# A change to a kernel

A Trainium2 kernel in raw Bass. Each change is traced through the code before it is run; then its result is given, and at the end why.

## The inputs

From the reference program:

~~~python
kernel_name = 'mk_vit_tower_postln_d1_tok_img768_r4_0e045a'
~~~

The reference program's inputs, by name, type and shape:

~~~text
x: float32 [64, 3, 224, 224]
L0_tok_W: float32 [192, 768]
L0_attn_log_slope: float32 [12]
L0_attn_Wq: float32 [192, 192]
L0_attn_Wk: float32 [192, 192]
L0_attn_Wv: float32 [192, 192]
L0_attn_Wo: float32 [192, 192]
L0_attn_Wg1: float32 [192, 16]
L0_attn_Wg2: float32 [16, 192]
L0_attn_ln_w: float32 [192]
L0_attn_ln_b: float32 [192]
L0_ffn_slots: float32 [64, 192]
L0_ffn_scale: float32 [64]
L0_ffn_fc1_weight: float32 [64, 192, 768]
L0_ffn_fc1_bias: float32 [64, 768]
L0_ffn_fc2_weight: float32 [64, 768, 192]
L0_ffn_fc2_bias: float32 [64, 192]
L0_ffn_norm_weight: float32 [192]
~~~

## The kernel

This version passes the check below. Parts that the changes do not touch are left out, as marked.

~~~python
from contextlib import ExitStack
import concourse.bass as bass
from concourse import mybir
F32 = mybir.dt.float32
F32R = mybir.dt.float32r
ALU = mybir.AluOpType
ACT = mybir.ActivationFunctionType
AX = mybir.AxisListType.X
NB, C_IN, IMG, PATCH = 64, 3, 224, 16
GRID = IMG // PATCH
TOK = GRID * GRID
T = TOK // 2
PT = 2 * TOK
NP = NB // 2
D = 192
KP = PATCH * PATCH * C_IN // 128
G = D // 2
# ... lines 18 to 23 stand in the diff
FJ = F // 128
NU = S // 2
RING = 6
# ... lines 27 to 34 stand in the diff
UH = HG // 2
# ... lines 36 to 42 stand in the diff
    y2_dram = nc.dram_tensor("y2_dram", [S, 2, NP, D], F32, kind="Internal").ap()
    y2_rows = y2_dram.rearrange("(u s) a p d -> u (s a p) d", s=2)
    out_v = out.rearrange("b t d -> (b t) d").rearrange("(p x m) d -> p m x d", x=4, m=T)
    with ExitStack() as ctx:
        def sb(name, shape):
            return ctx.enter_context(nc.sbuf_tensor(name, shape, F32))
# ... lines 49 to 55 stand in the diff
        assert region_at % 32 == 0, region_at
        fence = sb("fence", [128, REGION])
        def placer(at):
            at = [at]
            def place(name, shape, dtype=F32):
                size = 4
                for n in shape[1:]:
                    size *= n
                t = nc.alloc_sbuf_tensor_at(name, shape, dtype, offset=at[0])
                at[0] += -(-size // 32) * 32
                assert at[0] <= region_at + 4 * fence.shape[1], (name, at[0] - region_at)
                return t
            return place
        place = placer(region_at)
# ... lines 70 to 76 stand in the diff
        kh, kl = place("kh", [G, 2, PT], F32R), place("kl", [G, 2, PT], F32R)
        qT, ql = place("qT", [G, 2, PT]), place("ql", [G, 2, PT])
        qh = place("qh", [G, 2, PT], F32R)
        qmh, qml = place("qmh", [G, 2, HG, PT], F32R), place("qml", [G, 2, HG, PT], F32R)
        qd = place("qd", [G, 2, 2, T])
# ... lines 82 to 95 stand in the diff
        w1v, w2v = [], []
        for n in range(RING):
# ... lines 98 to 102 left out
        ybuf = place("ybuf", [G + 1, 2, 2, 2, NB])
        place = placer(region_at)
        y2r = place("y2r", [128, NP, D])
        place = placer(region_at + REST * 4 * (4 * F + 2 * FJ * D))
# ... lines 107 to 116 left out
        wo = sb("wo", [G, 2, D])
        slT = sb("slT", [G, 2, S])
        mask = sb("mask", [G, HG])
        slope, rslope = sb("slope", [T, H]), sb("rslope", [G, 2])
# ... lines 121 to 123 left out
        lnw, lnb, nw = sb("lnw", [T, D]), sb("lnb", [T, D]), sb("nw", [T, D])
        slst = sb("slst", [S, 4])
# ... lines 126 to 129 left out
        expo = sb("expo", [128, 4, 4])
        ve = sb("ve", [128, 3 + DEEP, 4])
        Ls, Es, Dn = sb("Ls", [128, TOK]), sb("Es", [128, TOK]), sb("Dn", [128, TOK])
        lmx, lneg, lsum, lrec = (sb(n, [128, 1]) for n in ("lmx", "lneg", "lsum", "lrec"))
        DT = sb("DT", [T, 2, 128])
        Lc, Ec, Cn = (sb(n, [T, 4, S]) for n in ("Lc", "Ec", "Cn"))
        cmx, csum, crec = (sb(n, [T, 4]) for n in ("cmx", "csum", "crec"))
        ysb = sb("ysb", [128, D])
        warm = sb("warm", [1, 2])
# ... lines 139 to 148 stand in the diff
        xh_rdy, xl_rdy = sem("xh_rdy"), sem("xl_rdy")
        hTh_rdy, hTl_rdy = sem("hTh_rdy"), sem("hTl_rdy")
        k_mm, k_sb = sem("k_mm"), sem("k_sb")
        kh_rdy, kl_rdy = sem("kh_rdy"), sem("kl_rdy")
# ... lines 153 to 161 stand in the diff
        pv_mm, og_sb = sem("pv_mm"), sem("og_sb")
        wo_mm = sem("wo_mm")
        mv1_rdy, rstd1_rdy = sem("mv1_rdy"), sem("rstd1_rdy")
        t1_rdy, t2_rdy = sem("t1_rdy"), sem("t2_rdy")
# ... lines 166 to 172 left out
        lg_mm, Ls_rdy, lmx_rdy, lneg_rdy = (sem(n) for n in ("lg_mm", "Ls_rdy", "lmx_rdy", "lneg_rdy"))
# ... lines 174 to 177 left out
        y_mm, y_sb, yT_mm, yT_sb = sem("y_mm"), sem("y_sb"), sem("yT_mm"), sem("yT_sb")
        cb_mm, cb_sb, comb_stored = sem("cb_mm"), sem("cb_sb"), sem("comb_stored")
        w_loaded = [sem(f"w_loaded{n}") for n in range(RING)]
        ybuf_rdy, fc1_mm, gelu_rdy = sem("ybuf_rdy"), sem("fc1_mm"), sem("gelu_rdy")
# ... lines 182 to 207 left out
        def phase3(eng, step):
            for n in range(DEEP):
                step(n, n, 0)
            with eng.Fori(1, NP // DEEP) as w:
                for n in range(DEEP):
                    step(DEEP * w + n, n, w)
        def at_start(w):
            return isinstance(w, int) and w == 0
# ... lines 216 to 230 stand in the diff
                sp.dma_start(w1v[n][0:G + 1], fc1[u]).then_inc(w_loaded[n], 16)
                sp.dma_start(w2v[n][:, :, :, :], fc2[u]).then_inc(w_loaded[n], 16)
            def store_h2(j):
                sp.wait_ge(h2_rdy, 4 * j + 4)
                sp.dma_start(h2_dram[j], h2[:, :, :]).then_inc(h2_stored, 16)
            def store_comb(j):
                sp.wait_ge(cb_sb, j + 1)
                sp.dma_start(comb_dram[j], cst[:, :]).then_inc(comb_stored, 16)
            def load_x(i):
                sp.wait_ge(xl_rdy, KP * i)
                sp.dma_start(x_sb[:, :, :], xT[i]).then_inc(x_loaded, 16)
# ... lines 242 to 254 left out
            sp.wait_ge(hT_mm, 2 * NP)
            load_weights(0, 0)
            sp.wait_ge(g_mm, 2 * NP)
            load_weights(1, 1)
            store_h2(NP - 2)
            sp.wait_ge(sc_mm, 4 * UNITS * NP)
            load_weights(2, 2)
            store_comb(NP - 3)
            sp.wait_ge(qd_rdy, 2 * NP)
# ... lines 264 to 266 left out
            sp.wait_ge(pv_mm, 4 * NP)
            sp.wait_ge(og_sb, 2 * NP)
# ... lines 269 to 271 left out
            def load_comb(p, n):
                sp.dma_start(cbuf[:, n], comb_dram[p]).then_inc(cbuf_loaded[n], 16)
            def load_h2(p, n):
                sp.dma_start(h2r[:, n], h2_dram[p]).then_inc(h2r_loaded[n], 16)
            def slot_step(u, n, more):
                sp.wait_ge(y2st_rdy, u + 1)
                sp.dma_start(y2_rows[u], y2st[:, n % 2, :]).then_inc(y2_stored[n % 2], 16)
# ... lines 279 to 285 left out
            sp.wait_ge(h2_stored, 16 * NP)
            sp.wait_ge(comb_stored, 16 * NP)
# ... lines 288 to 292 left out
            for par in range(2):
                sp.wait_ge(y2_stored[par], 16 * NU // 2)
            for n in range(DEEP):
                c = slice(n * NP // DEEP, (n + 1) * NP // DEEP)
                for a in range(2):
                    sp.dma_start(y2r[64 * a:64 * a + 64, c, :], y2_dram[:, a, c, :]).then_inc(y2r_loaded[n], 16)
            with sp.Fori(0, NP // DEEP - 1) as w:
                for n in range(DEEP):
                    p = DEEP * w + n
                    sp.wait_ge(cmb_mm, p + 1)
                    load_comb(p + DEEP, n)
                    sp.wait_ge(res_rdy, p + 1)
                    load_h2(p + DEEP, n)
            for n in range(DEEP):
                sp.wait_ge(out_stored[n], 16 * (NP // DEEP))
        @block.gpsimd
        def _(pool):
# ... lines 310 to 317 left out
            pool.wait_ge(ident_st, 1)
            pool.affine_select(out=ident[:, :], in_=ident[:, :], compare_op=ALU.not_equal, fill=1.0, base=0,
                               pattern=[[-1, 128]], channel_multiplier=1).then_inc(ident_st, 1)
            pool.wait_ge(mask_st, 1)
            pool.affine_select(out=mask[:, :], in_=mask[:, :], compare_op=ALU.is_ge, fill=0.0, base=0,
                               pattern=[[-HD, HG]], channel_multiplier=1).then_inc(mask_st, 1)
            pool.wait_ge(mask_st, 2)
            pool.affine_select(out=mask[:, :], in_=mask[:, :], compare_op=ALU.is_ge, fill=0.0, base=HD - 1,
# ... lines 326 to 345 stand in the diff
                if d and not a:
                    dispatch_shift(i - 2)
                if a:
                    pool.wait_ge(qh_rdy, i + 1)
                    pool.tensor_tensor(ql[:, :, :], qT[:, :, :], qh[:, :, :].bitcast(F32), ALU.subtract)\
                        .then_inc(ql_rdy, 1)
# ... lines 352 to 365 stand in the diff
                    dispatch_shift(i - 2)
                if d:
                    dispatch_weights(i - 2)
                if more:
                    split_x(i + 1, range(KP // 2, KP))
# ... lines 371 to 374 left out
            def first_norm(j):
                pool.wait_ge(mv1_rdy, 4 * j + 4)
                pool.tensor_tensor(ve[0:T, 0], mv1[:, :, 1], expo[0:T, 3], ALU.add).then_inc(ve1_rdy, 1)
                pool.wait_ge(ve1_rdy, j + 1)
                pool.tensor_tensor(rstd1[:, :], ve[0:T, 0], expo[0:T, 0], ALU.pow).then_inc(rstd1_rdy, 1)
            def second_norm(j):
                pool.wait_ge(mv2_rdy, 4 * j + 4)
                pool.tensor_tensor(ve[0:T, 1], mv2[:, :, 1], expo[0:T, 3], ALU.add).then_inc(ve2_rdy, 1)
                pool.wait_ge(ve2_rdy, j + 1)
                pool.tensor_tensor(rstd2[:, :], ve[0:T, 1], expo[0:T, 0], ALU.pow).then_inc(rstd2_rdy, 1)
                pool.wait_ge(rstd2_rdy, j + 1)
                pool.tensor_tensor(ms[:, :], mv2[:, :, 1], rstd2[:, :], ALU.mult).then_inc(ms_rdy, 1)
                pool.wait_ge(ms_rdy, 2 * j + 1)
                pool.tensor_tensor(ms[:, :], ms[:, :], rstd2[:, :], ALU.mult).then_inc(ms_rdy, 1)
                pool.wait_ge(ms_rdy, 2 * j + 2)
                pool.tensor_tensor(ve[0:T, 2], ms[:, :], expo[0:T, 3], ALU.add).then_inc(ve3_rdy, 1)
                pool.wait_ge(ve3_rdy, j + 1)
                pool.tensor_tensor(rr[:, :], ve[0:T, 2], expo[0:T, 0], ALU.pow).then_inc(rr_rdy, 1)
            def tokens(j):
                pool.wait_ge(nrm_rdy, j + 1)
                pool.tensor_tensor(invn[:, :], nrm[:, :], expo[0:T, 0], ALU.pow).then_inc(invn_rdy, 1)
# ... lines 396 to 399 left out
            def dispatch_shift(j):
                pool.wait_ge(lmx_rdy, j + 1)
                pool.tensor_tensor(lneg[:, :], lmx[:, :], expo[:, 2, 0:1], ALU.mult).then_inc(lneg_rdy, 1)
            def dispatch_weights(j):
                pool.wait_ge(lrec_rdy, j + 1)
                pool.tensor_tensor(Dn[:, :], Es[:, :], lrec[:, 0:1].to_broadcast([128, TOK]), ALU.mult).then_inc(Dn_rdy, 1)
            def combine_weights(j):
                pool.wait_ge(crec_rdy, j + 1)
                pool.tensor_tensor(Cn[:, :, :], Ec[:, :, :], crec[:, :].unsqueeze(2).to_broadcast([T, 4, S]),
# ... lines 409 to 420 stand in the diff
                pool.tensor_tensor(ve[0:T, 3 + n], mv3[:, n, :, 1], expo[0:T, 3], ALU.add).then_inc(ve4_rdy, 1)
                pool.wait_ge(ve4_rdy, p + 1)
                pool.tensor_tensor(rstd3[:, n], ve[0:T, 3 + n], expo[0:T, 0], ALU.pow).then_inc(rstd3_rdy, 1)
# ... lines 424 to 430 left out
            with pool.Fori(0, NP // DEEP - 1) as w:
# ... lines 432 to 435 left out
                    bias(p + DEEP, n)
            for n in range(DEEP):
# ... lines 438 to 444 stand in the diff
            act.activation(kdec[:, :], slope[:, :], ACT.Exp, scale=left[:, 0:1]).then_inc(tables, 1)
# ... lines 446 to 452 stand in the diff
                act.wait_ge(x_loaded, 16 * i + 16)
                c = slice(k * KP // 2, (k + 1) * KP // 2)
                act.activation(xh[:, c], x_sb[:, c], ACT.Copy).then_inc(xh_rdy, 1)
            for k in range(2):
                round_x(0, k)
            def step(i, a, c, d, d_before, more):
                if a:
                    act.wait_ge(hT_mm, 2 * i + 1)
                    act.activation(hT[:, 0], ps[0:G, 0, 0:PT], ACT.Copy).then_inc(hT_sb, 1)
                    act.wait_ge(hT_sb, 2 * i + 1)
                    act.activation(hTh[:, 0], hT[:, 0], ACT.Copy).then_inc(hTh_rdy, 1)
                if d:
                    act.wait_ge(tokT_mm, i - 1)
                    act.activation(tokT[:, :, :], ps[0:G, 5:7, 0:PT], ACT.Copy).then_inc(tokT_sb, 1)
                if a:
                    act.wait_ge(hT_mm, 2 * i + 2)
# ... lines 469 to 477 stand in the diff
                        act.wait_ge(q_mm, 2 * i + g + 1)
                        act.activation(qT[:, g], ps[0:G, g, 0:PT], ACT.Silu).then_inc(q_sb, 1)
                    act.wait_ge(q_sb, 2 * i + 2)
                    act.activation(qh[:, :, :], qT[:, :, :], ACT.Copy).then_inc(qh_rdy, 1)
                    for g in range(2):
                        act.wait_ge(k_mm, 2 * i + g + 1)
# ... lines 484 to 516 stand in the diff
                act.wait_ge(y_mm, j + 1)
                act.activation(ysb[:, :], ps[:, 7, 0:D], ACT.Copy).then_inc(y_sb, 1)
                if d_before:
                    act.wait_ge(comb_stored, 16 * j)
                act.wait_ge(cb_mm, j + 1)
                act.activation(cst[:, :], ps[:, 4, 0:TOK], ACT.Copy).then_inc(cb_sb, 1)
                act.wait_ge(yT_mm, j + 1)
                for k in range(2):
# ... lines 525 to 532 stand in the diff
            def slot_step(u, n, v):
                act.wait_ge(fc1_mm, u + 1)
# ... lines 535 to 537 left out
            def out_step(p, n, w):
# ... lines 539 to 542 left out
                for t in range(4):
                    act.activation(o_sb[:, n, t], res[:, n, t], ACT.Identity,
                                   bias=nb3[:, n, t:t + 1], scale=rstd3[:, n, t:t + 1]).then_inc(o_rdy, 1)
# ... lines 546 to 549 left out
        def _(dve):
            dve.memset(ident[:, :], 0.0).then_inc(ident_st, 1)
# ... lines 552 to 561 stand in the diff
            dve.wait_ge(sl_st, 3)
            dve.reciprocal(slst[:, 2:3], slst[:, 1:2]).then_inc(sl_st, 1)
# ... lines 564 to 581 stand in the diff
                dve.wait_ge(wo_mm, 2 * j + x + 1)
                for t in (2 * x, 2 * x + 1):
                    dve.bn_stats(st1[:, t, :], ps[0:T, 2 + x, (t % 2) * D:(t % 2) * D + D])
            def first_norm(j, d):
# ... lines 586 to 590 left out
                for t in range(4):
                    dve.wait_ge(mv1_rdy, 4 * j + t + 1)
                    dve.scalar_tensor_tensor(t2[0:T, t], ps[0:T, 2 + t // 2, (t % 2) * D:(t % 2) * D + D],
                                             mv1[:, t, 0:1], lnw[:, :], ALU.subtract, ALU.mult)\
                        .then_inc(t1_rdy, 1)
            def residual(j):
                dve.wait_ge(rstd1_rdy, j + 1)
                for t in range(4):
# ... lines 599 to 604 stand in the diff
                dve.drain()
                for t in range(4):
                    dve.bn_aggr(mv2[:, t, :], st2[:, t, :]).then_inc(mv2_rdy, 1)
            def second_norm(j):
                dve.wait_ge(mv2_rdy, 4 * j + 4)
                dve.wait_ge(rstd2_rdy, j + 1)
                if not (isinstance(j, int) and j == 0):
                    dve.wait_ge(h2_stored, 16 * j)
                for t in range(4):
                    dve.tensor_scalar(h2[0:T, t], t2[0:T, t], mv2[:, t, 0:1], rstd2[:, t:t + 1],
                                      ALU.subtract, ALU.mult).then_inc(h2_rdy, 1)
            def slot_tokens(j, d):
# ... lines 617 to 619 left out
                for t in range(4):
                    dve.wait_ge(h2_rdy, 4 * j + t + 1)
                    dve.scalar_tensor_tensor(xn[0:T, t], h2[0:T, t], rr[:, t:t + 1], nw[:, :],
                                             ALU.mult, ALU.mult).then_inc(xn_rdy, 1)
# ... lines 624 to 629 left out
                dve.tensor_scalar(nrm[:, :], ss[:, :], EPS * EPS, None, ALU.max).then_inc(nrm_rdy, 1)
            def decay(i, k, units=range(UNITS)):
# ... lines 632 to 634 left out
                for u in units:
                    h0 = UNIT[u][0]
                    dve.wait_ge(sc_mm, 4 * UNITS * i + UNITS * k + u + 1)
                    src = ps[0:T, 2 + (UNITS * k + u) % SC_BANKS, 0:UH * T].rearrange("p (h n) -> p h n", h=UH)
                    dst = p_sb[:, k % 2, u].rearrange("p (h n) -> p h n", h=UH)
                    dve.tensor_tensor(dst, src, dec[:, g * HG + h0:g * HG + h0 + UH], ALU.mult).then_inc(p_rdy, 1)
# ... lines 641 to 648 stand in the diff
                dve.scalar_tensor_tensor(og[:, g], gt[:, g], 1.0, ps[0:G, 5 + g, 0:PT],
                                         ALU.add, ALU.mult).then_inc(og_sb, 1)
            def maxima(j):
                dve.wait_ge(Ls_rdy, j + 1)
                dve.reduce_max(lmx[:, :], Ls[:, :], AX).then_inc(lmx_rdy, 1)
                dve.wait_ge(lt_mm, j + 1)
                lt = ps[0:T, 0, 0:256].rearrange("p (x s) -> p x s", s=S)
                dve.reduce_max(cmx[:, :], lt, AX).then_inc(cmx_rdy, 1)
                dve.wait_ge(cmx_rdy, j + 1)
                dve.tensor_tensor(Lc[:, :, :], lt, cmx[:, :].unsqueeze(2).to_broadcast([T, 4, S]),
                                  ALU.subtract).then_inc(Lc_rdy, 1)
# ... lines 660 to 666 left out
            def step(i, a, c, d, d_before, more):
# ... lines 668 to 670 left out
                for g in range(2):
                    if c and g == 0:
                        statistics(i - 1, 0)
                    if a:
                        dve.wait_ge(hTh_rdy, 2 * i + g + 1)
                        dve.tensor_tensor(hTl[:, g], hT[:, g], hTh[:, g].bitcast(F32), ALU.subtract)\
                            .then_inc(hTl_rdy, 1)
                if c:
                    statistics(i - 1, 1)
# ... lines 680 to 689 stand in the diff
                                          ps[0:T, 5 + x, 0:2 * D].rearrange("p (t d) -> p t d", t=2),
                                          lnb[:, :].unsqueeze(1).to_broadcast([T, 2, D]), ALU.add)\
# ... lines 692 to 705 stand in the diff
                                      ps[0:G, 6, 0:4 * G].rearrange("p (x h d) -> p x h d", x=4, h=HG),
                                      mask[:, :].unsqueeze(1).unsqueeze(3).to_broadcast([G, 4, HG, HD]),
                                      ALU.mult).then_inc(s_sb, 1)
# ... lines 709 to 715 left out
                if c:
                    second_norm(i - 1)
# ... lines 718 to 721 left out
                    slot_tokens(i - 1, d)
# ... lines 723 to 728 stand in the diff
                dve.tensor_copy(hgT[:, :, :].rearrange("p (x j) b -> p x (j b)", x=2), ps[:, 2:4, 0:FH])\
# ... lines 730 to 735 left out
            def out_step(p, n, w):
# ... lines 737 to 750 left out
                if not (at_start(w) and n == 0):
                    shift(p - 1, (n - 1) % DEEP)
            def shift(p, n):
                dve.wait_ge(rstd3_rdy, p + 1)
                dve.scalar_tensor_tensor(nb3[:, n], mv3[:, n, :, 0], -1.0, rstd3[:, n],
                                         ALU.mult, ALU.mult).then_inc(nb3_rdy, 1)
            phase3(dve, out_step)
# ... lines 758 to 788 stand in the diff
                    for k in range(2):
                        mm = pe.matmul(ps[0:T, 2 + x, (t % 2) * D:(t % 2) * D + D],
                                       og[0:G, k, t * T:(t + 1) * T], wo[0:G, k], start=(k == 0), stop=(k == 1))
                mm.then_inc(wo_mm, 1)
            def embed(i, g, c):
                if c:
                    pe.wait_ge(g_sb, 2 * i - 1 + g)
                for k in range(KP):
                    if g == 0:
                        pe.wait_ge(xl_rdy, KP * i + k + 1)
                    c = slice(g * G, (g + 1) * G)
                    mm = product(ps[0:G, g, 0:PT], wh[:, k, c], wl[:, k, c], xh[:, k], xl[:, k],
                                 k == 0, k == KP - 1)
                mm.then_inc(hT_mm, 1)
            def scores(i, k, c):
                g, a = ORDER[k]
# ... lines 805 to 810 stand in the diff
                        pe.wait_ge(p_rdy, 4 * UNITS * i + unit - SC_BANKS + 1)
# ... lines 812 to 816 left out
                    n = slice(a * TOK + mt * T, a * TOK + mt * T + T)
                    h = slice(h0, h0 + UH)
                    product(ps[0:T, 2 + unit % SC_BANKS, 0:UH * T].rearrange("p (h n) -> p h n", h=UH),
# ... lines 820 to 825 stand in the diff
                        mm = pe.transpose(ps[0:T, 5, a * D + g * G:a * D + (g + 1) * G],
                                          kT[:, g, a * TOK:a * TOK + T], ident[0:G, 0:G])
# ... lines 828 to 857 left out
            def slot_inputs_turned(j):
# ... lines 859 to 861 left out
                mm.then_inc(yT_mm, 1)
# ... lines 863 to 874 left out
            def logits(j):
# ... lines 876 to 880 left out
                mm.then_inc(lg_mm, 1)
            def logits_turned(j):
                pe.wait_ge(Ls_rdy, j + 1)
# ... lines 884 to 898 left out
            def step(i, a, c, d, d_before, more):
# ... lines 900 to 913 left out
                if a:
# ... lines 915 to 917 left out
                    for t in range(4):
                        for k in range(2):
                            mm = pe.transpose(ps[0:T, 5 + t // 2, (t % 2) * D + k * G:(t % 2) * D + (k + 1) * G],
# ... lines 921 to 934 stand in the diff
                            mm = pe.matmul(ps[0:T, 4 + 3 * (t // 2), (t % 2) * D:(t % 2) * D + D],
# ... lines 936 to 944 stand in the diff
                if d:
                    if a:
                        pe.wait_ge(v_sb, 2 * i + 2)
                    else:
# ... lines 949 to 954 stand in the diff
                    logits_turned(i - 2)
# ... lines 956 to 968 left out
                if d:
                    if not a:
                        pe.wait_ge(cb_sb, i - 2)
                    combine_turned(i - 2)
# ... lines 973 to 978 stand in the diff
                    pe.wait_ge(y2st_rdy, u - 1)
# ... lines 980 to 984 left out
            def slot_step(u, n, v):
                start = isinstance(u, int) and u == 0
                pe.wait_ge(w_loaded[n], 32 * v + 32)
                pe.wait_ge(ybuf_rdy, u + 1)
# ... lines 989 to 1009 left out
            def out_step(p, n, w):
                pe.wait_ge(cbuf_loaded[n], 16 * w + 16)
                pe.wait_ge(y2b_rdy, p + 1)
                if not at_start(w):
                    pe.wait_ge(res_rdy, p + 1 - DEEP)
                for t in range(4):
                    a, k = t // 2, t % 2
                    mm = pe.matmul(ps[0:T, 2 * n + a, k * D:(k + 1) * D],
                                   cbuf[64 * a:64 * a + 64, n, k * T:(k + 1) * T],
# ... lines 1019 to 1025 stand in the diff
    from concourse.bass_utils import run_bass_kernel_spmd
    g = {k: np.asarray(v) for k, v in inputs.items()}
    x = g["x"].reshape(NP, 2, C_IN, GRID, PATCH, GRID, PATCH).transpose(0, 4, 6, 2, 1, 3, 5)
# ... lines 1029 to 1038 stand in the diff
        "ln_w": g["L0_attn_ln_w"],
        "ln_b": g["L0_attn_ln_b"],
        "slots": g["L0_ffn_slots"],
        "scale": g["L0_ffn_scale"].reshape(S, 1),
        "fc1": np.concatenate([
            g["L0_ffn_fc1_weight"].reshape(NU, 2, 2, G, F).transpose(0, 3, 1, 2, 4),
            np.stack([np.zeros((NU, 1, 2, F), np.float32), g["L0_ffn_fc1_bias"].reshape(NU, 1, 2, F)], axis=3),
# ... lines 1046 to 1059 left out
~~~

## The check

Each version is built for the chip and then run in the instruction-level simulator with its race detector on. The run must end, and the outputs must be finite and agree with the reference within bounds. A version can fail by a data race, a semaphore race, a deadlock, NaN or inf, wrong values, a read of memory that it has not written, or a refusal by the build. The simulator fills memory that was never written with NaN and refuses most reads of bytes that still belong to an earlier tile. The race detector takes semaphore waits and drains, with what follows from them, as order. Queue order serves between TensorE's matmuls and transposes, except in the row-tile case below; on another engine it does not order a compute instruction's write after an earlier compute instruction's read, whatever the distance. It also counts as data races, when nothing orders them, two engines on one PSUM bank and 32-partition quadrant, reads included; two matmuls from different row tiles of one tiling mode into one bank and quadrant; and two Pool instructions in which different Q7 cores both read or both write the same 16 partitions, the cores being counted from each operand's start partition. A wait on an engine's compute instruction covers its earlier compute instructions. Most reads of SBUF or PSUM bytes last written under another tensor's name are refused, padding included.

## Change 1, to the kernel above

~~~diff
--- before.py
+++ after.py
@@ -18,6 +18,9 @@
 H = 12
 HD = D // H
 HG = H // 2
+RANK = 16
+ZL, ZT = 32, 64
+ZK = ZT + RANK
 S = 64
 F = 768
 FH = F // 2
@@ -27,8 +30,8 @@
 TURNS, REST = NU // RING, NU % RING
 assert RING % 2 == 0 and REST % 2 == 0
 DEEP = 4
-REGION = 35640
-QM_AT = 4 * (3 * KP * PT + 2 * KP * D + 6 * 2 * D + 9 * 2 * PT)
+REGION = 36240
+QM_AT = 4 * (3 * KP * PT + 2 * KP * D + 2 * 2 * (2 * D + RANK) + 9 * 2 * PT)
 BANK = 512
 EPS = 1e-5
 ORDER = [(0, 0), (0, 1), (1, 0), (1, 1)]
@@ -36,7 +39,7 @@
 UNIT = [(0, 0), (UH, 0), (0, 1), (UH, 1)]
 UNITS = len(UNIT)
 SC_BANKS = 3
-def vit_tower(nc, xT, W, Wqk, Wv, Wo, Wg1T, Wg2, log_slope, row_slope, ln_w, ln_b, slots, scale, fc1, fc2, fc2b,
+def vit_tower(nc, xT, W, Wq, Wk, Wv, Wo, Wg1, Wg2, log_slope, row_slope, ln_w, ln_b, slots, scale, fc1, fc2, fc2b,
               norm_w, out):
     h2_dram = nc.dram_tensor("h2_dram", [NP, T, 4, D], F32, kind="Internal").ap()
     comb_dram = nc.dram_tensor("comb_dram", [NP, 128, TOK], F32, kind="Internal").ap()
@@ -49,7 +52,7 @@
         def sem(name):
             return ctx.enter_context(nc.semaphore(name))
         ps = ctx.enter_context(nc.psum_tensor("ps", [128, 8, BANK], F32))
-        yT = sb("yT", [G + 1, 2, S, NB])
+        yT = sb("yT", [G, 2, S, NB])
         ident = sb("ident", [128, 128])
         b2 = sb("b2", [128, D])
         region_at = nc.sbuf_base
@@ -70,7 +73,8 @@
         x_sb = place("x_sb", [128, KP, PT])
         xh, xl = place("xh", [128, KP, PT], F32R), place("xl", [128, KP, PT], F32R)
         wh, wl = place("wh", [128, KP, D], F32R), place("wl", [128, KP, D], F32R)
-        pjh, pjl = place("pjh", [G, 3, 2, D], F32R), place("pjl", [G, 3, 2, D], F32R)
+        wqh, wql = place("wqh", [G, 2, D + RANK], F32R), place("wql", [G, 2, D + RANK], F32R)
+        wkh, wkl = place("wkh", [G, 2, D], F32R), place("wkl", [G, 2, D], F32R)
         hT = place("hT", [G, 2, PT])
         hTh, hTl = place("hTh", [G, 2, PT], F32R), place("hTl", [G, 2, PT], F32R)
         kT = place("kT", [G, 2, PT])
@@ -82,14 +86,14 @@
         vpad = place("vpad", [T, 4, H * 32])
         dec = place("dec", [T, H, T])
         gt = place("gt", [G, 2, PT])
+        zt, zs, gw = place("zt", [RANK, PT]), place("zs", [ZK, PT], F32R), place("gw", [ZK, D], F32R)
         kts = place("kts", [T, 2, D])
         state = place("state", [G, 4, G])
         wv = place("wv", [G, 2, D])
         p_sb = place("p_sb", [T, 2, UNITS, UH * T])
         place = placer(region_at + QM_AT)
         wst = place("wst", [128, KP, D])
-        pst = place("pst", [G, 3, 2, D])
-        wg1, wg2 = place("wg1", [16, D]), place("wg2", [16, D])
+        wqst, wkst, gst = place("wqst", [G, 2, D + RANK]), place("wkst", [G, 2, D]), place("gst", [ZK, D])
         sl, slq = place("sl", [S, D]), place("slq", [S, D])
         dist, steps = place("dist", [T, T]), place("steps", [G, T])
         place = placer(region_at)
@@ -139,10 +143,11 @@
         cst = sb("cst", [128, TOK])
         st3, mv3 = sb("st3", [T, DEEP, 4, 6]), sb("mv3", [T, DEEP, 4, 2])
         rstd3, nb3 = sb("rstd3", [T, DEEP, 4]), sb("nb3", [T, DEEP, 4])
+        first_loaded, gst_zeroed = sem("first_loaded"), sem("gst_zeroed")
         loaded, ident_st, mask_st, dist_st = sem("loaded"), sem("ident_st"), sem("mask_st"), sem("dist_st")
         expo_st = sem("expo_st")
         zeroed, dec_exp, dec_rdy = sem("zeroed"), sem("dec_exp"), sem("dec_rdy")
-        wg_mm, wg_sb, wo_halved = sem("wg_mm"), sem("wg_sb"), sem("wo_halved")
+        wo_halved, ones_rdy = sem("wo_halved"), sem("ones_rdy")
         sl_st, slT_mm, slT_sb = sem("sl_st"), sem("slT_mm"), sem("slT_sb")
         x_loaded = sem("x_loaded")
         hT_mm, hT_sb = sem("hT_mm"), sem("hT_sb")
@@ -153,9 +158,11 @@
         qh_rdy, ql_rdy, qd_rdy = sem("qh_rdy"), sem("ql_rdy"), sem("qd_rdy")
         kt_mm, kts_rdy, s_mm, s_sb = sem("kt_mm"), sem("kts_rdy"), sem("s_mm"), sem("s_sb")
         w_split, tables = sem("w_split"), sem("tables")
+        z_sb, zh_rdy, zl_rdy = sem("z_sb"), sem("zh_rdy"), sem("zl_rdy")
         g_mm, g_sb = sem("g_mm"), sem("g_sb")
         q_mm, q_sb = sem("q_mm"), sem("q_sb")
-        qmh_rdy, qml_rdy = sem("qmh_rdy"), sem("qml_rdy")
+        qmh_rdy, qmh0_rdy = sem("qmh_rdy"), sem("qmh0_rdy")
+        qml_rdy, qml1_rdy = sem("qml_rdy"), sem("qml1_rdy")
         v_mm, v_sb = sem("v_mm"), sem("v_sb")
         ht_mm, hb_sb = sem("ht_mm"), sem("hb_sb")
         sc_mm, p_rdy = sem("sc_mm"), sem("p_rdy")
@@ -216,15 +223,19 @@
         block = ctx.enter_context(nc.Block())
         @block.sync
         def _(sp):
+            first = [(slope[:, :], log_slope.partition_broadcast(T)), (rslope[:, :], row_slope), (wst[:, :, :], W)]
+            assert len(first) == N_FIRST
             loads = [
-                (wst[:, :, :], W), (pst[:, 0:2], Wqk), (wv[:, :, :], Wv), (wo[:, :, :], Wo), (wg1[:, :], Wg1T),
-                (wg2[:, :], Wg2), (slope[:, :], log_slope.partition_broadcast(T)), (rslope[:, :], row_slope),
-                (lnw[:, :], ln_w.partition_broadcast(T)), (lnb[:, :], ln_b.partition_broadcast(T)),
+                (wqst[:, :, 0:D], Wq), (wqst[:, :, D:D + RANK], Wg1), (wkst[:, :, :], Wk), (wv[:, :, :], Wv),
+                (lnb[:, :], ln_b.partition_broadcast(T)), (wo[:, :, :], Wo), (lnw[:, :], ln_w.partition_broadcast(T)),
                 (nw[:, :], norm_w.partition_broadcast(T)), (sl[:, :], slots), (slst[:, 3:4], scale),
                 (b2[0:S, :], fc2b), (b2[S:128, :], fc2b),
-            ]
+            ] + [(gst[r:r + RANK, :], Wg2) for r in (0, ZL, ZT)]
             assert len(loads) == N_LOADS
+            for dst, src in first:
+                sp.dma_start(dst, src).then_inc(first_loaded, 16)
             sp.dma_start(x_sb[:, :, :], xT[0]).then_inc(x_loaded, 16)
+            sp.wait_ge(gst_zeroed, 1)
             for dst, src in loads:
                 sp.dma_start(dst, src).then_inc(loaded, 16)
             def load_weights(u, n):
@@ -326,20 +337,20 @@
                                pattern=[[HD, HG]], channel_multiplier=-1).then_inc(mask_st, 1)
             pool.wait_ge(dist_st, 3)
             pool.tensor_scalar(dist[:, :], dist[:, :], 0.0, None, ALU.max).then_inc(dist_st, 1)
-            pool.wait_ge(sl_st, 1)
-            pool.wait_ge(expo_st, 4)
-            pool.tensor_tensor(slst[:, 1:2], slst[:, 0:1], expo[0:S, 1, 0:1], ALU.pow).then_inc(sl_st, 1)
-            pool.wait_ge(sl_st, 2)
-            pool.tensor_scalar(slst[:, 1:2], slst[:, 1:2], EPS, None, ALU.max).then_inc(sl_st, 1)
-            pool.wait_ge(dec_exp, H)
-            pool.affine_select(out=dec[:, :, :], in_=dec[:, :, :], compare_op=ALU.is_ge, fill=0.0, base=0,
-                               pattern=[[0, H], [1, T]], channel_multiplier=-1).then_inc(dec_rdy, 1)
             def split_x(i, chunks):
                 for k in chunks:
                     pool.wait_ge(xh_rdy, 2 * i + k // (KP // 2) + 1)
                     pool.tensor_tensor(xl[:, k], x_sb[:, k], xh[:, k].bitcast(F32), ALU.subtract)\
                         .then_inc(xl_rdy, 1)
             split_x(0, range(KP))
+            pool.wait_ge(dec_exp, H)
+            pool.affine_select(out=dec[:, :, :], in_=dec[:, :, :], compare_op=ALU.is_ge, fill=0.0, base=0,
+                               pattern=[[0, H], [1, T]], channel_multiplier=-1).then_inc(dec_rdy, 1)
+            pool.wait_ge(sl_st, 1)
+            pool.wait_ge(expo_st, 4)
+            pool.tensor_tensor(slst[:, 1:2], slst[:, 0:1], expo[0:S, 1, 0:1], ALU.pow).then_inc(sl_st, 1)
+            pool.wait_ge(sl_st, 2)
+            pool.tensor_scalar(slst[:, 1:2], slst[:, 1:2], EPS, None, ALU.max).then_inc(sl_st, 1)
             def step(i, a, c, d, d_before, more):
                 if c:
                     first_norm(i - 1)
@@ -352,14 +363,19 @@
                     pool.wait_ge(kh_rdy, i + 1)
                     pool.tensor_tensor(kl[:, :, :], kT[:, :, :], kh[:, :, :].bitcast(F32), ALU.subtract)\
                         .then_inc(kl_rdy, 1)
-                if c:
-                    second_norm(i - 1)
-                if a:
+                    for m in range(UH, HG):
+                        pool.tensor_tensor(qml[:, 1, m], ql[:, 1], mask[:, m:m + 1].to_broadcast([G, PT]), ALU.mult)\
+                            .then_inc(qml1_rdy, 1)
+                    pool.wait_ge(zh_rdy, 2 * i + 1)
+                    pool.tensor_tensor(zs[ZL:ZL + RANK, :], zt[:, :], zs[0:RANK, :].bitcast(F32), ALU.subtract)\
+                        .then_inc(zl_rdy, 1)
                     for g in range(2):
                         pool.wait_ge(q_sb, 2 * i + g + 1)
                         pool.tensor_tensor(qd[:, g], qT[:, g].rearrange("p (a c m) -> p a c m", a=2, c=2)[:, :, 1],
                                            qdec[:, g].unsqueeze(1).to_broadcast([G, 2, T]), ALU.mult)\
                             .then_inc(qd_rdy, 1)
+                if c:
+                    second_norm(i - 1)
                 if more:
                     split_x(i + 1, range(KP // 2))
                 if d and a:
@@ -409,12 +425,11 @@
                                    ALU.mult).then_inc(Cn_rdy, 1)
             phase1(pool, step)
             pool.wait_ge(yT_sb, 2 * NP)
-            pool.wait_ge(zeroed, 3)
             def slot_step(u, n, v):
                 if not (isinstance(u, int) and u < 2):
                     pool.wait_ge(fc1_mm, u - 1)
                 src = yT[:, :, :, :].rearrange("p k (u s) b -> p k u s b", s=2)
-                pool.tensor_copy(ybuf[:, n % 2], src[:, :, u]).then_inc(ybuf_rdy, 1)
+                pool.tensor_copy(ybuf[0:G, n % 2], src[:, :, u]).then_inc(ybuf_rdy, 1)
             phase2(pool, slot_step)
             def out_rstd(p, n):
                 pool.wait_ge(mv3_rdy, 4 * p + 4)
@@ -438,7 +453,7 @@
                 out_rstd(NP - DEEP + n, n)
         @block.scalar
         def _(act):
-            act.wait_ge(loaded, 16 * N_LOADS)
+            act.wait_ge(first_loaded, 16 * N_FIRST)
             act.wait_ge(dist_st, 4)
             for h in range(H):
                 act.activation(dec[:, h, :], dist[:, :], ACT.Exp, scale=slope[:, h:h + 1]).then_inc(dec_exp, 1)
@@ -446,7 +461,7 @@
             for g in range(2):
                 act.activation(qdec[:, g], steps[:, :], ACT.Exp, scale=rslope[:, g:g + 1]).then_inc(tables, 1)
             act.wait_ge(mask_st, 3)
-            act.wait_ge(zeroed, 3)
+            act.wait_ge(zeroed, 2)
             def use_table(func):
                 act.activation(warm[:, 1:2], warm[:, 0:1], func)
             def round_x(i, k):
@@ -469,9 +484,6 @@
                     act.activation(hT[:, 1], ps[0:G, 1, 0:PT], ACT.Copy).then_inc(hT_sb, 1)
                     act.wait_ge(hT_sb, 2 * i + 2)
                     act.activation(hTh[:, 1], hT[:, 1], ACT.Copy).then_inc(hTh_rdy, 1)
-                if more:
-                    round_x(i + 1, 0)
-                if a:
                     use_table(ACT.Silu)
                 if a:
                     for g in range(2):
@@ -484,33 +496,42 @@
                         act.activation(kT[:, g], ps[0:G, g, 0:PT], ACT.Silu).then_inc(k_sb, 1)
                     act.wait_ge(k_sb, 2 * i + 2)
                     act.activation(kh[:, :, :], kT[:, :, :], ACT.Copy).then_inc(kh_rdy, 1)
-                    masked_queries(i, 0)
+                    masked_queries(0, range(UH, HG))
                     for g in range(2):
                         act.wait_ge(v_mm, 2 * i + g + 1)
                         dst = vpad[:, 2 * g:2 * g + 2].rearrange("p t (j q d) -> p (t j) q d", q=4, d=HD)
                         src = ps[0:T, 4 + 3 * g, 0:2 * D].rearrange("p (j q d) -> p j q d", q=2, d=HD)
                         act.activation(dst[:, :, 0:4:3, :], src, ACT.Silu).then_inc(v_sb, 1)
+                    act.wait_ge(z_sb, i + 1)
+                    for row in (0, ZT):
+                        act.activation(zs[row:row + RANK, :], zt[:, :], ACT.Copy).then_inc(zh_rdy, 1)
+                    masked_queries(1, range(HG))
+                if d:
+                    act.wait_ge(lg_mm, i - 1)
+                    act.activation(Ls[:, :], ps[:, 7, 0:TOK], ACT.Copy).then_inc(Ls_rdy, 1)
+                if a:
                     if c:
                         act.wait_ge(og_sb, 2 * i)
                     for g in range(2):
                         act.wait_ge(g_mm, 2 * i + g + 1)
                         act.activation(gt[:, g], ps[0:G, g, 0:PT], ACT.Tanh, scale=0.5).then_inc(g_sb, 1)
-                    masked_queries(i, 1)
-                if d:
-                    act.wait_ge(lg_mm, i - 1)
-                    act.activation(Ls[:, :], ps[:, 7, 0:TOK], ACT.Copy).then_inc(Ls_rdy, 1)
+                if more:
+                    round_x(i + 1, 0)
+                if d:
+                    use_table(ACT.Exp)
+                    exponentials(i - 2)
                 if more:
                     round_x(i + 1, 1)
                 if d:
-                    use_table(ACT.Exp)
                     dispatch(i - 2, d_before)
-            def dispatch(j, d_before):
+            def exponentials(j):
                 act.wait_ge(lneg_rdy, j + 1)
                 act.wait_ge(Ls_rdy, j + 1)
                 act.activation(Es[:, :], Ls[:, :], ACT.Exp, bias=lneg[:, 0:1], accum_out=lsum[:, 0:1])\
                     .then_inc(Es_rdy, 1)
                 act.wait_ge(Lc_rdy, j + 1)
                 act.activation(Ec[:, :, :], Lc[:, :, :], ACT.Exp).then_inc(Ec_rdy, 1)
+            def dispatch(j, d_before):
                 act.wait_ge(dt_mm, j + 1)
                 act.activation(DT[:, :, :], ps[0:T, 1, 0:256].rearrange("p (c s) -> p c s", c=2),
                                ACT.Copy).then_inc(DT_sb, 1)
@@ -525,8 +546,8 @@
                     dst = yT[0:G, k].rearrange("x s (a p) -> x a s p", a=2)[:, :, :, j]
                     src = ps[0:G, 7, 128 * k:128 * k + 128].rearrange("x (a s) -> x a s", a=2)
                     act.activation(dst, src, ACT.Copy).then_inc(yT_sb, 1)
-            def masked_queries(i, g):
-                for m in range(HG):
+            def masked_queries(g, heads):
+                for m in heads:
                     last = act.activation(qmh[:, g, m], qT[:, g], ACT.Identity, scale=mask[:, m:m + 1])
                 last.then_inc(qmh_rdy, 1)
             phase1(act, step)
@@ -552,10 +573,24 @@
             dve.memset(mask[:, :], 1.0).then_inc(mask_st, 1)
             for n, e in enumerate((-0.5, 0.5, -1.0, EPS)):
                 dve.memset(expo[:, n], e).then_inc(expo_st, 1)
+            dve.memset(gst[:, :], 0.0).then_inc(gst_zeroed, 1)
             dve.memset(warm[:, :], 0.0).then_inc(zeroed, 1)
             dve.memset(vpad[:, :, :], 0.0).then_inc(zeroed, 1)
-            dve.memset(yT[G:G + 1, :, :, :], 1.0).then_inc(zeroed, 1)
+            dve.wait_ge(zeroed, 2)
+            dve.tensor_copy(zs[:, :].rearrange("p (a n) -> p a n", a=2), vpad[0:ZK, 0:2, 0:TOK]).then_inc(zeroed, 1)
+            dve.wait_ge(first_loaded, 16 * N_FIRST)
+            dve.tensor_copy(wh[:, :, :], wst[:, :, :]).then_inc(w_split, 1)
+            dve.wait_ge(w_split, 1)
+            dve.tensor_tensor(wl[:, :, :], wst[:, :, :], wh[:, :, :].bitcast(F32), ALU.subtract).then_inc(w_split, 1)
             dve.wait_ge(loaded, 16 * N_LOADS)
+            dve.tensor_copy(wqh[:, :, :], wqst[:, :, :]).then_inc(w_split, 1)
+            dve.tensor_copy(wkh[:, :, :], wkst[:, :, :]).then_inc(w_split, 1)
+            dve.tensor_copy(gw[:, :], gst[:, :]).then_inc(w_split, 1)
+            dve.wait_ge(w_split, 5)
+            dve.tensor_tensor(wql[:, :, :], wqst[:, :, :], wqh[:, :, :].bitcast(F32), ALU.subtract).then_inc(w_split, 1)
+            dve.tensor_tensor(wkl[:, :, :], wkst[:, :, :], wkh[:, :, :].bitcast(F32), ALU.subtract).then_inc(w_split, 1)
+            low = slice(ZT, ZK)
+            dve.tensor_tensor(gw[low, :], gst[low, :], gw[low, :].bitcast(F32), ALU.subtract).then_inc(w_split, 1)
             dve.tensor_scalar(wo[0:G], wo[0:G], 0.5, None, ALU.mult).then_inc(wo_halved, 1)
             dve.tensor_tensor_reduce(out=slq[:, :], in0=sl[:, :], in1=sl[:, :], scale=1.0, scalar=0.0,
                                      op0=ALU.mult, op1=ALU.add, accum_out=slst[:, 0:1]).then_inc(sl_st, 1)
@@ -564,18 +599,10 @@
             dve.wait_ge(sl_st, 4)
             dve.tensor_scalar(slq[:, :], sl[:, :], slst[:, 2:3], slst[:, 3:4], ALU.mult, ALU.mult)\
                 .then_inc(sl_st, 1)
-            dve.wait_ge(wg_mm, 1)
-            dve.tensor_copy(pst[:, 2], ps[0:G, 0, 0:2 * D].rearrange("p (k d) -> p k d", k=2)).then_inc(wg_sb, 1)
-            dve.wait_ge(wg_sb, 1)
-            dve.tensor_copy(wh[:, :, :], wst[:, :, :]).then_inc(w_split, 1)
-            dve.tensor_copy(pjh[:, :, :, :], pst[:, :, :, :]).then_inc(w_split, 1)
-            dve.wait_ge(w_split, 2)
-            dve.tensor_tensor(wl[:, :, :], wst[:, :, :], wh[:, :, :].bitcast(F32), ALU.subtract).then_inc(w_split, 1)
-            dve.tensor_tensor(pjl[:, :, :, :], pst[:, :, :, :], pjh[:, :, :, :].bitcast(F32), ALU.subtract)\
-                .then_inc(w_split, 1)
             dve.wait_ge(slT_mm, 1)
-            dve.tensor_copy(slT[:, :, :], ps[0:G, 1, 0:2 * S].rearrange("p (k s) -> p k s", k=2))\
+            dve.tensor_copy(slT[:, :, :], ps[0:G, 7, 0:2 * S].rearrange("p (k s) -> p k s", k=2))\
                 .then_inc(slT_sb, 1)
+            dve.wait_ge(mask_st, 3)
             dve.wait_ge(dec_rdy, 1)
             dve.wait_ge(tables, 3)
             def statistics(j, x):
@@ -599,6 +626,7 @@
                     dve.wait_ge(t1_rdy, 4 * j + t + 1)
                     dve.scalar_tensor_tensor(t2[0:T, t], t2[0:T, t], rstd1[:, t:t + 1], hb[0:T, t],
                                              ALU.mult, ALU.add).then_inc(t2_rdy, 1)
+            def residual_statistics(j):
                 for t in range(4):
                     dve.wait_ge(t2_rdy, 4 * j + t + 1)
                     dve.bn_stats(st2[:, t, :], t2[0:T, t])
@@ -641,8 +669,7 @@
             def masked_queries(g, heads):
                 for m in heads:
                     last = dve.tensor_scalar(qml[:, g, m], ql[:, g], mask[:, m:m + 1], None, ALU.mult)
-                if HG - 1 in heads:
-                    last.then_inc(qml_rdy, 1)
+                last.then_inc(qml_rdy, 1)
             def gated(i, g):
                 dve.wait_ge(pv_mm, 4 * i + 2 * g + 2)
                 dve.wait_ge(g_sb, 2 * i + g + 1)
@@ -680,10 +707,18 @@
                     first_norm(i - 1, d)
                     if not a:
                         maxima(i - 2)
-                    residual(i - 1)
-                    if not a:
+                        residual(i - 1)
+                        residual_statistics(i - 1)
                         sums(i - 2)
                 if a:
+                    dve.wait_ge(q_mm, 2 * i + 2)
+                    dve.tensor_copy(zt[:, :], ps[G:G + RANK, 1, 0:PT]).then_inc(z_sb, 1)
+                    dve.wait_ge(qh_rdy, i + 1)
+                    for m in range(UH):
+                        last = dve.tensor_scalar(qmh[:, 0, m], qh[:, 0].bitcast(F32), mask[:, m:m + 1], None, ALU.mult)
+                    last.then_inc(qmh0_rdy, 1)
+                    if c:
+                        residual(i - 1)
                     for x in range(2):
                         dve.wait_ge(ht_mm, 2 * i + x + 1)
                         dve.tensor_tensor(hb[:, 2 * x:2 * x + 2],
@@ -692,14 +727,15 @@
                             .then_inc(hb_sb, 1)
                     dve.wait_ge(ql_rdy, i + 1)
                     masked_queries(0, range(HG))
-                    masked_queries(1, range(UH))
                     dve.wait_ge(kt_mm, i + 1)
                     dve.tensor_tensor(kts[:, :, :].rearrange("p a (h d) -> p a h d", h=H),
                                       ps[0:T, 5, 0:2 * D].rearrange("p (a h d) -> p a h d", a=2, h=H),
                                       kdec[:, :].unsqueeze(1).unsqueeze(3).to_broadcast([T, 2, H, HD]),
                                       ALU.mult).then_inc(kts_rdy, 1)
+                    masked_queries(1, range(UH))
                     decay(i, 0)
-                    masked_queries(1, range(UH, HG))
+                    if c:
+                        residual_statistics(i - 1)
                     decay(i, 1, range(2))
                     dve.wait_ge(s_mm, i + 1)
                     dve.tensor_tensor(state[:, :, :].rearrange("p x (h d) -> p x h d", h=HG),
@@ -723,6 +759,8 @@
                 if a:
                     gated(i, 1)
             phase1(dve, step)
+            dve.wait_ge(yT_mm, NP)
+            dve.memset(ybuf[G:G + 1, :, :, :, :], 1.0).then_inc(ones_rdy, 1)
             def slot_step(u, n, v):
                 par = n % 2
                 dve.wait_ge(tr_mm, u + 1)
@@ -758,31 +796,31 @@
             shift(NP - 1, DEEP - 1)
         @block.tensor
         def _(pe):
-            pe.wait_ge(loaded, 16 * N_LOADS)
-            pe.wait_ge(ident_st, 2)
-            for k in range(2):
-                mm = pe.matmul(ps[0:G, 0, k * D:(k + 1) * D], wg1[:, k * G:(k + 1) * G], wg2[:, :],
-                               start=True, stop=True)
-            mm.then_inc(wg_mm, 1)
-            pe.wait_ge(sl_st, 5)
-            for k in range(2):
-                mm = pe.transpose(ps[0:G, 1, k * S:(k + 1) * S], slq[:, k * G:(k + 1) * G], ident[0:S, 0:S])
-            mm.then_inc(slT_mm, 1)
-            pe.wait_ge(wg_sb, 1)
-            pe.wait_ge(w_split, 4)
-            pe.wait_ge(slT_sb, 1)
-            pe.wait_ge(wo_halved, 1)
+            pe.wait_ge(w_split, 2)
             def product(out, hi, lo, x_hi, x_lo, start, stop):
                 pe.matmul(out, hi, x_lo, start=start, stop=False)
                 pe.matmul(out, lo, x_hi, start=False, stop=False)
                 return pe.matmul(out, hi, x_hi, start=False, stop=stop)
-            def project(i, g, n, done):
+            def project(i, g, hi, lo, done, more=0):
                 for k in range(2):
                     pe.wait_ge(hTl_rdy, 2 * i + k + 1)
-                    c = slice(g * G, (g + 1) * G)
-                    mm = product(ps[0:G, g, 0:PT], pjh[:, n, k, c], pjl[:, n, k, c], hTh[:, k], hTl[:, k],
+                    c = slice(g * G, (g + 1) * G + more)
+                    mm = product(ps[0:G + more, g, 0:PT], hi[:, k, c], lo[:, k, c], hTh[:, k], hTl[:, k],
                                  k == 0, k == 1)
                 mm.then_inc(done, 1)
+            def gate(i):
+                pe.wait_ge(k_sb, 2 * i + 2)
+                pe.wait_ge(zh_rdy, 2 * i + 2)
+                pe.wait_ge(zl_rdy, i + 1)
+                for g in range(2):
+                    pe.matmul(ps[0:G, g, 0:PT], gw[:, g * G:(g + 1) * G], zs[:, :], start=True, stop=True)\
+                        .then_inc(g_mm, 1)
+            def slots_turned():
+                pe.wait_ge(ident_st, 2)
+                pe.wait_ge(sl_st, 5)
+                for k in range(2):
+                    mm = pe.transpose(ps[0:G, 7, k * S:(k + 1) * S], slq[:, k * G:(k + 1) * G], ident[0:S, 0:S])
+                mm.then_inc(slT_mm, 1)
             def project_out(j, x):
                 pe.wait_ge(og_sb, 2 * j + 2)
                 for t in (2 * x, 2 * x + 1):
@@ -805,6 +843,10 @@
                 pe.wait_ge(kl_rdy, i + 1)
                 pe.wait_ge(qmh_rdy, 2 * i + g + 1)
                 pe.wait_ge(qml_rdy, 2 * i + g + 1)
+                if g == 0:
+                    pe.wait_ge(qmh0_rdy, i + 1)
+                else:
+                    pe.wait_ge(qml1_rdy, (HG - UH) * (i + 1))
                 for u, (h0, mt) in enumerate(UNIT):
                     unit = UNITS * k + u
                     if unit >= SC_BANKS:
@@ -820,6 +862,7 @@
                             kh[:, g, n], kl[:, g, n], qmh[:, g, h, n], qml[:, g, h, n],
                             True, True).then_inc(sc_mm, 1)
             def keys_turned(i):
+                pe.wait_ge(k_sb, 2 * i + 2)
                 pe.wait_ge(hb_sb, 2 * i + 2)
                 for a in range(2):
                     for g in range(2):
@@ -921,14 +964,23 @@
                                               hT[:, k, t * T:(t + 1) * T], ident[0:G, 0:G])
                         if t % 2:
                             mm.then_inc(ht_mm, 1)
-                    for g in range(2):
-                        project(i, g, 0, q_mm)
+                    if at_start(i):
+                        pe.wait_ge(loaded, 16 * N_LOADS)
+                        pe.wait_ge(w_split, 8)
+                        pe.wait_ge(wo_halved, 1)
+                        slots_turned()
+                    project(i, 0, wqh, wql, q_mm)
+                    project(i, 1, wqh, wql, q_mm, more=RANK)
                     for g in range(2):
                         pe.wait_ge(q_sb, 2 * i + g + 1)
-                        project(i, g, 1, k_mm)
+                        if g == 1:
+                            pe.wait_ge(z_sb, i + 1)
+                        project(i, g, wkh, wkl, k_mm)
                     for t in range(4):
                         if t == 0 and d_before:
                             pe.wait_ge(cb_sb, i - 2)
+                        if t == 2 and at_start(i):
+                            pe.wait_ge(slT_sb, 1)
                         if t == 2 and d_before:
                             pe.wait_ge(yT_sb, 2 * i - 4)
                         for k in range(2):
@@ -936,9 +988,6 @@
                                            hT[:, k, t * T:(t + 1) * T], wv[:, k], start=(k == 0), stop=(k == 1))
                         if t % 2:
                             mm.then_inc(v_mm, 1)
-                    for g in range(2):
-                        pe.wait_ge(k_sb, 2 * i + g + 1)
-                        project(i, g, 2, g_mm)
                     keys_turned(i)
                     scores(i, 0, c)
                     states(i)
@@ -949,6 +998,7 @@
                         pe.wait_ge(yT_sb, 2 * i - 4)
                     logits(i - 2)
                 if a:
+                    gate(i)
                     scores(i, 1, c)
                     pe.wait_ge(g_sb, 2 * i + 2)
                 if d:
@@ -973,6 +1023,7 @@
                     slot_inputs_turned(i - 2)
             phase1(pe, step)
             pe.wait_ge(cb_sb, NP)
+            pe.wait_ge(ones_rdy, 1)
             def fc2_pair(u, n):
                 pe.wait_ge(hgT_rdy, u + 1)
                 if not (isinstance(u, int) and u < 2):
@@ -1019,7 +1070,7 @@
                                    y2b[64 * a:64 * a + 64, n, :], start=True, stop=True)
                 mm.then_inc(cmb_mm, 1)
             phase3(pe, out_step)
-N_LOADS = 15
+N_FIRST, N_LOADS = 3, 15
 def kernel(**inputs):
     import numpy as np
     import concourse.bacc as bacc
@@ -1029,10 +1080,11 @@
     arrays = {
         "xT": x.reshape(NP, KP, 128, PT).transpose(0, 2, 1, 3),
         "W": g["L0_tok_W"].T.reshape(KP, 128, D).transpose(1, 0, 2),
-        "Wqk": np.stack([g[f"L0_attn_W{n}"].reshape(2, G, D) for n in "qk"]).transpose(2, 0, 1, 3),
+        "Wq": g["L0_attn_Wq"].reshape(2, G, D).transpose(1, 0, 2),
+        "Wk": g["L0_attn_Wk"].reshape(2, G, D).transpose(1, 0, 2),
         "Wv": g["L0_attn_Wv"].reshape(2, G, D).transpose(1, 0, 2),
         "Wo": g["L0_attn_Wo"].reshape(2, G, D).transpose(1, 0, 2),
-        "Wg1T": g["L0_attn_Wg1"].T,
+        "Wg1": g["L0_attn_Wg1"].reshape(2, G, RANK).transpose(1, 0, 2),
         "Wg2": g["L0_attn_Wg2"],
         "log_slope": g["L0_attn_log_slope"],
         "row_slope": np.repeat(g["L0_attn_log_slope"], HD).reshape(2, G).T,
~~~

### Trace

1. The diff, hunk by hunk.
 - Constants: RANK=16, ZL=32, ZT=64, ZK=80; REGION 36240; new QM_AT.
 - Signature and host arrays: Wq, Wk and Wg1 arrive apart.
 - `yT` loses its 97th row, and `ybuf` row 96 gets the ones.
 - `pjh/pjl` become `wqh/wql/wkh/wkl`; `zt, zs, gw` and staging `wqst, wkst, gst` are new.
 - Semaphores added: first_loaded, gst_zeroed, ones_rdy, z_sb, zh_rdy, zl_rdy, qmh0_rdy, qml1_rdy.
 - SP: three first loads, then fifteen after `gst_zeroed`.
 - Pool: preamble reordered; `qml[:, 1, 3:6]` and `zs[32:48]` are new; `qd` moves ahead of `second_norm`.
 - ACT: masked heads split, `zs` copies added, exponentials split off.
 - DVE: weight splits, `zt` copy, three heads of `qmh`, residual split in two.
 - PE: `gate`, `slots_turned` in bank 7, q with 112 output rows in bank 1, later waits.

2. Layout in words, from region_at. The x buffers end at 7056, wh/wl at 9360, wqh/wql at 10192, wkh/wkl at 10960, and nine buffers of 784 end at 18016. QM_AT is 4*(7056+2304+1600+7056) = 4*18016, which agrees. After that come qmh/qml to 27424, qd 27816, vpad 29352, dec 30528, gt 31312, zt 31704, zs 32096, gw 32288, kts 32672, state 33056, wv 33440 and p_sb 35792, below 36240. The whole-SBUF total needs left-out lines; growth is 2400 bytes.

3. Does staging under `qmh` still have readers when `qmh` is written? Staging spans 2736 words, inside qmh's 4704. ACT writes heads 3 to 5 of g=0 after `q_mm`. PE had by then waited `w_split` 8 and `sl_st` 5 and issued the slot transposes, so the readers of wqst, wkst, gst, sl and slq are done. `dist` and `steps`, read by ACT, lie under `qmh[:, 1, 0]`; DVE waits `dec_rdy` and `tables` 3 before its steps, and ACT waits `z_sb` from DVE. That chain closes it.

4. Counts. `w_split`: wh 1, wl 2, wqh 3, wkh 4, gw 5, then 6, 7, 8. `loads`: 12 + 3 = 15; `first`: 3. `qmh_rdy` and `qml_rdy` each rise two a step; `qml1_rdy` rises three, matching `(HG - UH) * (i + 1)`.

5. Could the start deadlock? DVE waits `slT_mm` before its steps. PE reaches `slots_turned` in step 0 after the embedding (needs `w_split` 2, `xl_rdy`) and the hT transposes (hT from ACT). Pool runs `split_x(0)` before waiting `sl_st`, and DVE reaches `sl_st` 1 from the loads. No printed wait there needs a DVE step; lines 915-917 are left out.

6. PSUM. q for g=1 writes rows 0 to 111 of bank 1. DVE reads rows 96 to 111 (quadrant 3) while ACT reads rows 0 to 95 (quadrants 0 to 2). Different quadrants do not collide. The k projection for g=1 waits `q_sb` and `z_sb`. `slots_turned` uses bank 7, and v at t=2 waits `slT_sb` in step 0. The gate waits `k_sb` 2i+2 before reusing banks 0 and 1.

7. Gate values. Rows 0-15 of `gw` hold the high part, rows 32-47 the high part, and rows 64-79 the low part. `zs` holds high, low and high z there. The rows between are zero on both sides: `gst` by memset, `zs` by the copy from zeroed `vpad`. The sum is the three-term product.

8. Weight slot 2 spans 10752 to 16128. `qT` now starts at 15664, so it lies partly inside. Does Pool's `qd` still read `qT` when the DMA lands? SP runs `store_h2(NP - 2)` first. It waits `h2_rdy`, which follows `rstd2_rdy` from Pool's `second_norm(NP - 2)` in step NP-1, now issued after `qd`. The move closes this one.

9. `ybuf` row 96: DVE waits `yT_mm` NP, behind every phase-1 matmul that reads the region, then sets the ones. PE waits `ones_rdy`. Pool writes rows 0 to 95 only.

10. The new Pool instructions, in queue order for one step with `a`:
 - `ql` written, `.then_inc(ql_rdy, 1)`;
 - `pool.wait_ge(kh_rdy, i + 1)`, then `kl`;
 - three times `pool.tensor_tensor(qml[:, 1, m], ql[:, 1], ...)`;
 - `pool.wait_ge(zh_rdy, 2 * i + 1)`, then `zs[ZL:ZL + RANK, :]` from `zt` and `zs[0:RANK]`;
 - two `qd`.
 Does a wait stand between the write of `ql` and Pool's own read of it? `kh_rdy` comes from ACT, after `k_sb` and PE's k projection, and none of these waits `ql_rdy`. Elsewhere Pool waits on its own results, as with `pool.wait_ge(ve1_rdy, j + 1)` before the pow. Here only queue order and one intervening `kl` stand between. Start partitions are both 0, so each core reads what it wrote itself. Whether the detector accepts that distance is not settled by the printed lines.

11. Which Q7 core writes `zs[32:48]`? Counted from the operand's start partition 32, it is core 0. The `qml` writes before it start at partition 0 and cover 96 partitions, so core 2 writes partitions 32 to 47. The `qd` writes after it do the same. The Trainium skill's GPSIMD page says consecutive Pool instructions are no barrier between the cores; each core goes on when its own share is done.

12. Is there an order between those instructions? `zh_rdy` comes from ACT's copy of `zt`, behind `z_sb`, `q_mm` and `v_mm`; none of these follows `qml1_rdy`, which only PE's g=1 scores wait on. After the `zs` write, `qd` waits only `q_sb`, met before. So core 0 and core 2 write the same 16 partitions with nothing ordering them, in step 0 and every later step with `a`. The check counts that pair as a data race even though the tensors differ. All other printed Pool operands start at partition 0, so the pairing is new.

13. Weighing. Waits, counts, banks, overlays and the gate arithmetic hold on the printed lines. The misplaced-core write in `zs[ZL:ZL + RANK, :]` is unordered against its neighbours on every schedule from the first step. Pool's read of `ql` without `ql_rdy` is a second, less certain suspect of the same kind. The forecast is a data race in step 0. The remaining doubt is whether the core rule needs common bytes.

Verdict before the run: it fails with a data race (chance of passing: 21 in 100).

### Result

The version failed with a data race.

~~~text
RaceCondition: Single-core race (core 0)
READ(ql_65) without proper synchronization with prior op WRITE(ql_65) which is Pool instruction #22, but this READ is only synchronized with Pool instructions through #21.
Prior Instruction I-489 :  PL TensorTensor wait:S[qh_rdy]>=1 out=[dt.float32@ql_65_set:[[784, 96], [1, 784]]] in=[dt.float32@qT_64_set:[[784, 96], [1, 784]], dt.float32@qh_66_set:[[784, 96], [1, 784]]] op=AluOpType.subtract  update:S[ql_rdy]++1
Current Instruction I-492 :  PL TensorTensor out=[dt.float32r@qml_68_set+3528:[[4704, 96], [1, 392]]] in=[dt.float32@ql_65_set+392:[[784, 96], [1, 392]], dt.float32@mask_set+3:[[6, 96], [0, 392]]] op=AluOpType.mult  update:S[qml1_rdy]++1
~~~

## Trying a fix

Step 10: Pool #22 (I-489) writes `ql`; I-492 reads it for `qml`, synchronized through #21. Supply `ql_rdy`. Order steps 11-12's core pair with `qml1_rdy` and `zl_rdy`. DVE also overwrites `hb` after `residual` reads it, its `t2_rdy` waits having moved later; restore one.

~~~diff
--- before.py
+++ after.py
@@ -364,10 +364,13 @@
                     pool.tensor_tensor(kl[:, :, :], kT[:, :, :], kh[:, :, :].bitcast(F32), ALU.subtract)\
                         .then_inc(kl_rdy, 1)
+                    pool.wait_ge(ql_rdy, i + 1)
                     for m in range(UH, HG):
                         pool.tensor_tensor(qml[:, 1, m], ql[:, 1], mask[:, m:m + 1].to_broadcast([G, PT]), ALU.mult)\
                             .then_inc(qml1_rdy, 1)
+                    pool.wait_ge(qml1_rdy, (HG - UH) * (i + 1))
                     pool.wait_ge(zh_rdy, 2 * i + 1)
                     pool.tensor_tensor(zs[ZL:ZL + RANK, :], zt[:, :], zs[0:RANK, :].bitcast(F32), ALU.subtract)\
                         .then_inc(zl_rdy, 1)
+                    pool.wait_ge(zl_rdy, i + 1)
                     for g in range(2):
                         pool.wait_ge(q_sb, 2 * i + g + 1)
@@ -720,4 +723,5 @@
                     if c:
                         residual(i - 1)
+                        dve.wait_ge(t2_rdy, 4 * i)
                     for x in range(2):
                         dve.wait_ge(ht_mm, 2 * i + x + 1)
~~~

Each new wait names a count that its own engine has already issued, so none can deadlock: `ql_rdy` i + 1, `qml1_rdy` three a step, `zl_rdy` i + 1, and `t2_rdy` 4 * i for residual i - 1. They order the `ql` read, the two sides of the `zs` write, and the `hb` overwrite. No buffer grows. The remaining risk is another hidden race in the left-out lines, since the run stopped in step 0; a pass is more likely than not. Chance of passing: 73 in 100.

The patched version passed the check.

The run confirms that the patched version passes in the simulator; it was not run on a chip. The patch cures the fault and keeps the whole change. It gives up overlap on Pool: no core starts the `zs` subtraction or the first `qd` until every core has finished the instruction before. The `zs` and `hb` waits were not tested alone, so the need for each is read from the code. The `t2_rdy` wait could equally stand at the end of `residual`.

## Why change 1 failed

The rule is the check's: waits and drains make order, and among compute instructions queue order serves only between TensorE's matmuls and transposes, except for two matmuls from different row tiles of one tiling mode into one bank and quadrant. In the printed lines before the change Pool did not read `ql`; its reader was DVE, behind `dve.wait_ge(ql_rdy, i + 1)`. The old `qml` work for g=1 therefore had the order that the new Pool loop lacked.

For `hb` the check's rule is that queue order on DVE does not place a write after an earlier read. Before the change the `t2_rdy` waits of the statistics loop stood inside `residual`, ahead of the next `hb` write.

On the chip the `ql` matter is unclear. Both operands start at partition 0 over 96 partitions, so each core reads its own output. The Trainium skill's GPSIMD page describes the stale read for partitions that a different core wrote. Whether a chip would meet the `hb` overwrite is not shown either.

The trace in hindsight. The forecast of a data race in step 0 was right, but its leading cause was not the reported one. Step 10 found the exact pair and left it open; step 13 then called it "a second, less certain suspect". The result settles that one intervening `kl` is not enough.

The `zs` pair of steps 11 and 12 comes later in Pool's queue and was not reported here. The patched version orders it with the `qml1_rdy` and `zl_rdy` waits.

Step 13's "Waits, counts, banks, overlays and the gate arithmetic hold on the printed lines" is false for the waits. Moving `residual_statistics` away took the `t2_rdy` waits from between DVE's reads of `hb` in `residual(i - 1)` and its next write of `hb`. The patched version adds `dve.wait_ge(t2_rdy, 4 * i)`; no run reported that race, so it rests on the code and the check's rule.

Step 8 rests in part on left-out weight-slot lines.

To carry over. When a change adds, on an engine other than TensorE, an instruction that reads what an earlier one of that engine wrote, or moves a block holding waits away from a buffer's next overwrite, look for a drain or for a wait that covers the earlier instruction. The wait may be on its own semaphore, on a later instruction of that engine, or on something that follows from either. Under this check, queue order on such an engine does not replace it.
